# A change to a kernel

A Trainium2 kernel in Tile. Each change is traced through the code before it is run; then its result is given, and at the end why.

## The inputs

The reference program's inputs, by name, type and shape:

~~~text
x: float32 [32, 512, 512]
adj: int32 [512, 512]
L0_gnn_W: float32 [512, 256]
L0_gnn_a: float32 [2, 256, 1]
L1_gnn_Wq: float32 [512, 512]
L1_gnn_bq: float32 [512]
L1_gnn_Wk: float32 [512, 512]
L1_gnn_bk: float32 [512]
L1_gnn_Wv: float32 [512, 512]
L1_gnn_bv: float32 [512]
L1_gnn_Wo: float32 [512, 512]
L1_gnn_bo: float32 [512]
~~~

## The kernel

This version passes the check below.

~~~python
import math
from contextlib import ExitStack
import concourse.bass as bass
import concourse.tile as tile
from concourse import mybir
from concourse.masks import make_identity
from concourse._compat import with_exitstack
F32 = mybir.dt.float32
BF16 = mybir.dt.bfloat16
AF = mybir.ActivationFunctionType
ALU = mybir.AluOpType
P = 128
G = 32
EPS = 1e-5
ALPHA = 0.2
NEG = -1000000000.0
MASKED = -1e30
MIN_INIT = 3e38
@with_exitstack
def kernel_body(
    ctx: ExitStack,
    tc: tile.TileContext,
    x: bass.AP,
    xt: bass.AP,
    adj: bass.AP,
    w: bass.AP,
    wt: bass.AP,
    a: bass.AP,
    wqt: bass.AP,
    wkt: bass.AP,
    wvt: bass.AP,
    wot: bass.AP,
    bq: bass.AP,
    bk: bass.AP,
    bv: bass.AP,
    bo: bass.AP,
    out: bass.AP,
):
    nc = tc.nc
    def _prelu(out, in_, bias):
        nc.scalar.activation(out, in_, AF.Identity, bias=bias)
        nc.vector.scalar_tensor_tensor(out, out, ALPHA, out, ALU.mult, ALU.max)
    B, N, F = x.shape
    F1 = w.shape[1]
    H = 8
    D = F // H
    NB = N // P
    FC = F // P
    OC = F1 // P
    NP = H // 2
    SCALE = 1.0 / math.sqrt(D)
    assert math.frexp(SCALE)[0] == 0.5 and D == 64
    const = ctx.enter_context(tc.tile_pool(name="const", bufs=1))
    io = ctx.enter_context(tc.tile_pool(name="io", bufs=1))
    act = ctx.enter_context(tc.tile_pool(name="act", bufs=1))
    prob = ctx.enter_context(tc.tile_pool(name="prob", bufs=2))
    small = ctx.enter_context(tc.tile_pool(name="small", bufs=4))
    dram = ctx.enter_context(tc.tile_pool(name="dram", bufs=2, space=bass.MemoryType.DRAM))
    ps_s = ctx.enter_context(tc.tile_pool(name="ps_s", bufs=4, space=bass.MemoryType.PSUM))
    ps_m = ctx.enter_context(tc.tile_pool(name="ps_m", bufs=4, space=bass.MemoryType.PSUM))
    ctx.enter_context(tc.manual_schedule(engines={mybir.EngineType.PE, mybir.EngineType.SP}))
    ident = const.tile([P, P], F32, name="ident")
    make_identity(nc, ident)
    eps = const.tile([P, 1], F32, name="eps")
    nc.gpsimd.memset(eps, EPS)
    w_sb = const.tile([P, FC, 2 + F1], F32, name="w_sb")
    mask0 = const.tile([P, NB, N], BF16, name="mask0")
    mask0t = const.tile([P, NB, N], BF16, name="mask0t")
    mask1 = const.tile([P, NB, N], BF16, name="mask1")
    wq_sb = const.tile([P, FC, F], F32, name="wq_sb")
    wk_sb = const.tile([P, FC, F], F32, name="wk_sb")
    wv_sb = const.tile([P, FC, F], F32, name="wv_sb")
    wo_sb = const.tile([P, FC, F], F32, name="wo_sb")
    bq_sb = const.tile([P, FC], F32, name="bq_sb")
    bqs_sb = const.tile([P, FC], F32, name="bqs_sb")
    bk_sb = const.tile([P, FC], F32, name="bk_sb")
    bv_sb = const.tile([P, FC], F32, name="bv_sb")
    bo_sb = const.tile([P, F], F32, name="bo_sb")
    st = {}
    def load_xt(b):
        xt_sb = io.tile([P, FC, N], F32, name=f"xt_{b}", tag="xt")
        src = xt[b].rearrange("(c p) n -> p c n", p=P)
        if b == 0:
            for i in range(NB):
                rows = slice(i * P, (i + 1) * P)
                nc.sync.dma_start(xt_sb[:, :, rows], src[:, :, rows])
        else:
            nc.sync.dma_start(xt_sb, src)
        st["xt", b] = xt_sb
    def load_x(b):
        x_sb = io.tile([P, NB, F], F32, name=f"x_{b}", tag="x", bufs=3)
        nc.sync.dma_start(x_sb, x[b].rearrange("(c p) f -> p c f", p=P))
        st["x1", b] = x_sb
    nc.sync.dma_start(w_sb[:, :, 2:], w.rearrange("(c p) o -> p c o", p=P))
    wt_sb = prob.tile([P, OC, F], F32, name="wt_sb", tag="pt", bufs=1)
    nc.sync.dma_start(wt_sb, wt.rearrange("(c p) f -> p c f", p=P))
    a_sb = const.tile([P, OC, 2], F32, name="a_sb")
    nc.sync.dma_start(a_sb, a)
    load_xt(0)
    adj_sb = prob.tile([P, NB, N], adj.dtype, name="adj_sb", tag="t", bufs=2)
    nc.sync.dma_start(adj_sb, adj.rearrange("(c p) n -> p c n", p=P))
    load_x(0)
    for dst, src in ((wq_sb, wqt), (wk_sb, wkt), (wv_sb, wvt)):
        nc.sync.dma_start(dst, src.rearrange("(c p) d -> p c d", p=P))
    adjp_sb = prob.tile([P, NB, N], adj.dtype, name="adjp_sb", tag="t", bufs=2)
    for g in range(4):
        nc.sync.dma_start(
            adjp_sb[g * G : (g + 1) * G],
            adj[g * P : (g + 1) * P].rearrange("(i q) n -> q i n", q=G),
        )
    nc.sync.dma_start(wo_sb, wot.rearrange("(c p) d -> p c d", p=P))
    nc.gpsimd.dma_start(bq_sb, bq)
    nc.gpsimd.dma_start(bk_sb, bk)
    with nc.allow_non_contiguous_dma(reason="512 numbers, once"):
        nc.gpsimd.dma_start(bv_sb, bv.rearrange("(c p) -> p c", p=P))
    nc.gpsimd.dma_start(bo_sb, bo.partition_broadcast(P))
    pa = ps_m.tile([P, FC, 2], F32, name="pa", tag="m")
    for c in range(FC):
        for o in range(OC):
            nc.tensor.matmul(
                pa[:, c, :],
                wt_sb[:, o, c * P : (c + 1) * P],
                a_sb[:, o, :],
                start=(o == 0),
                stop=(o == OC - 1),
            )
    nc.vector.tensor_copy(w_sb[:, :, :2], pa)
    def masks0():
        maskf = prob.tile([P, NB, N], F32, name="maskf", tag="et", bufs=1)
        for c in range(NB):
            nc.vector.tensor_scalar(
                maskf[:, c, :], adj_sb[:, c, :], -1.0, -NEG, ALU.add, ALU.mult
            )
            nc.vector.tensor_copy(mask0[:, c, :], maskf[:, c, :])
        for j in range(NB):
            pm = ps_m.tile([P, N], F32, name=f"pm_{j}", tag="m")
            for i in range(NB):
                nc.tensor.transpose(
                    pm[:, i * P : (i + 1) * P], maskf[:, i, j * P : (j + 1) * P], ident
                )
            nc.vector.tensor_copy(mask0t[:, j, :], pm)
    def masks1():
        for c in range(NB):
            nc.vector.tensor_scalar(
                mask1[:, c, :].rearrange("p (g i q) -> p i g q", g=4, i=NB),
                adjp_sb[:, c, :].rearrange("p (i g q) -> p i g q", g=4, i=NB),
                0.0,
                MASKED,
                ALU.is_equal,
                ALU.mult,
            )
        nc.vector.tensor_scalar(bqs_sb, bq_sb, SCALE, None, ALU.mult)
    def matmul_f(ps, lhs, rhs):
        for c in range(FC):
            nc.tensor.matmul(ps, lhs(c), rhs(c), start=(c == 0), stop=(c == FC - 1))
    def psum(name):
        return ps_m.tile([P, N], F32, name=name, tag="m")
    def layernorm(z, name, tiles=range(NB)):
        lo, hi = tiles[0], tiles[-1] + 1
        stats = small.tile([P, NB, 6], F32, name=f"stats_{name}", tag="stats")
        mv = small.tile([P, NB, 2], F32, name=f"mv_{name}", tag="mv")
        for i in tiles:
            nc.vector.bn_stats(stats[:, i, :], z[:, i, :])
            nc.vector.bn_aggr(mv[:, i, :], stats[:, i, :])
        rstd = small.tile([P, NB], F32, name=f"rstd_{name}", tag="rstd")
        nc.scalar.activation(rstd[:, lo:hi], mv[:, lo:hi, 1], AF.Sqrt, bias=eps)
        nc.vector.reciprocal(rstd[:, lo:hi], rstd[:, lo:hi])
        for i in tiles:
            nc.vector.tensor_scalar(
                z[:, i, :],
                z[:, i, :],
                mv[:, i, 0:1],
                rstd[:, i : i + 1],
                ALU.subtract,
                ALU.mult,
            )
    def minus_max(out, scores, mask, least):
        nc.vector.tensor_tensor_reduce(
            out=out,
            in0=scores,
            in1=mask,
            scale=-1.0,
            scalar=MIN_INIT,
            op0=ALU.add,
            op1=ALU.min,
            accum_out=least,
        )
    def transpose_blocks(t, i, src):
        nc.vector.transpose(
            t[:, :, :, i, :].rearrange("p r c q -> p c r q"),
            src.rearrange("p (c r k) -> p c r k", r=4, k=G),
        )
    def move_one(dst, t):
        for g in range(4):
            for r in range(4):
                nc.sync.dma_start(
                    dst[r * G : (r + 1) * G, g], t[g * G : (g + 1) * G, r]
                )
    def move_pair(dst, t):
        for g in range(4):
            for r in range(4):
                nc.sync.dma_start(
                    dst[r * G : (r + 1) * G, g], t[g * G : (g + 1) * G, r]
                )
    def row_of(column, ps):
        for i in range(NB):
            nc.tensor.transpose(
                ps[:, i * P : (i + 1) * P], column(i).to_broadcast([P, P]), ident
            )
    def l0_project(b, i):
        if i == 0:
            h_sb = act.tile([P, NB, F1 + 3], F32, name=f"h_{b}", tag="h")
            nc.gpsimd.memset(h_sb[:, :, F1 + 2 :], 1.0)
            st["h", b] = h_sb
        xt_sb, h_sb, z = st["xt", b], st["h", b], st["x1", b]
        ph = ps_m.tile([P, 2 + F1], F32, name=f"ph_{b}_{i}", tag="m")
        matmul_f(ph, lambda c: xt_sb[:, c, i * P : (i + 1) * P], lambda c: w_sb[:, c, :])
        nc.scalar.copy(h_sb[:, i, : F1 + 2], ph)
        nc.gpsimd.tensor_tensor(
            z[:, i, F1:], z[:, i, F1:], h_sb[:, i, 2 : F1 + 2], ALU.add
        )
    def l0_maxima(b):
        h_sb = st["h", b]
        pn = psum(f"pn_{b}")
        row_of(lambda i: h_sb[:, i, 1:2], pn)
        least = small.tile([P, NB], F32, name=f"least0_{b}", tag="least0", bufs=2)
        for i in range(NB):
            e = prob.tile([P, N], F32, name=f"e_{b}_{i}", tag="p", bufs=6)
            _prelu(e, pn, h_sb[:, i, 0:1])
            minus_max(e, e, mask0[:, i, :], least[:, i : i + 1])
        pself = psum(f"pself_{b}")
        row_of(lambda i: h_sb[:, i, 0:1], pself)
        et = prob.tile([P, NB, N], F32, name=f"et_{b}", tag="et", bufs=1)
        for j in range(NB):
            _prelu(et[:, j, :], pself, h_sb[:, j, 1:2])
            nc.gpsimd.tensor_tensor(et[:, j, :], et[:, j, :], mask0t[:, j, :], ALU.add)
        st["l0", b] = et, least
    def l0_weights(b):
        et, least = st["l0", b]
        pl = psum(f"pl_{b}")
        row_of(lambda i: least[:, i : i + 1], pl)
        for j in range(NB):
            nc.vector.tensor_tensor(et[:, j, :], et[:, j, :], pl, ALU.add)
            nc.scalar.activation(et[:, j, :], et[:, j, :], AF.Exp)
    def l0_values(b, i):
        h_sb, z = st["h", b], st["x1", b]
        et, _ = st["l0", b]
        po = ps_m.tile([P, F1 + 1], F32, name=f"po_{b}_{i}", tag="m")
        for j in range(NB):
            nc.tensor.matmul(
                po,
                et[:, j, i * P : (i + 1) * P],
                h_sb[:, j, 2:],
                start=(j == 0),
                stop=(j == NB - 1),
            )
        inv = small.tile([P, 1], F32, name=f"inv0_{b}_{i}", tag="inv0", bufs=2)
        nc.vector.reciprocal(inv, po[:, F1:])
        nc.vector.scalar_tensor_tensor(
            z[:, i, :F1], po[:, :F1], inv, z[:, i, :F1], ALU.mult, ALU.add
        )
    def l0_end(b):
        z = st["x1", b]
        layernorm(z, f"0_{b}")
        t = prob.tile([P, 4, FC, NB, G], F32, name=f"x1t_b_{b}", tag="et", bufs=1)
        for i in range(NB):
            transpose_blocks(t, i, z[:, i, :])
        x1t = act.tile([P, 4, FC, NB, G], F32, name=f"x1t_{b}", tag="x1t", bufs=2)
        move_one(x1t, t)
        st["x1t", b] = x1t
    def l0_end_first():
        z = st["x1", 0]
        for i in range(NB):
            layernorm(z, f"0_0_{i}", [i])
        for i in range(NB):
            l0_project(1, i)
        x1t = act.tile([P, 4, FC, NB, G], F32, name="x1t_0", tag="x1t", bufs=2)
        for i in range(NB):
            px = psum(f"px_{i}")
            for c in range(FC):
                cols = slice(c * P, (c + 1) * P)
                nc.tensor.transpose(px[:, cols], z[:, i, cols], ident)
            nc.scalar.copy(
                x1t[:, :, :, i, :].rearrange("p g c q -> p c g q"),
                px.rearrange("p (c g q) -> p c g q", c=FC, g=4),
            )
        st["x1t", 0] = x1t
    def add_bias(b):
        z = st["x1", b]
        for i in range(NB):
            nc.gpsimd.tensor_tensor(z[:, i, :], z[:, i, :], bo_sb, ALU.add)
    def project(b, hp, what):
        x1t = st["x1t", b]
        cols = slice(hp * P, (hp + 1) * P)
        w_t = wq_sb if what == "q" else wk_sb
        ps = psum(f"p{what}_{b}_{hp}")
        matmul_f(
            ps,
            lambda c: w_t[:, c, cols],
            lambda c: x1t[:, :, c].rearrange("p g i q -> p g (i q)"),
        )
        t = act.tile([P, N], F32, name=f"{what}_{b}_{hp}", tag=what, bufs=2)
        if what == "q":
            nc.scalar.activation(
                t, ps, AF.Identity, bias=bqs_sb[:, hp : hp + 1], scale=SCALE
            )
        else:
            nc.scalar.activation(t, ps, AF.Identity, bias=bk_sb[:, hp : hp + 1])
        st[what, b, hp] = t
    def project_v(b, i):
        x1t = st["x1t", b]
        v = act.tile([P, F], F32, name=f"v_{b}_{i}", tag="v", bufs=6)
        ps = psum(f"pv_{b}_{i}")
        matmul_f(
            ps,
            lambda c: x1t[:, i, c].rearrange("p i q -> p (i q)"),
            lambda c: wv_sb[:, c, :],
        )
        nc.scalar.copy(v, ps)
        st["v", b, i] = v
    def head_scores(b, hp, i):
        q, k = st["q", b, hp], st["k", b, hp]
        if i == 0:
            st["t", b, hp] = prob.tile(
                [P, 4, 2, FC, NB, G], F32, name=f"t_{b}_{hp}", tag="t", bufs=2
            )
            st["tot", b, hp] = small.tile(
                [P, 2, NB], F32, name=f"tot_{b}_{hp}", tag="total", bufs=3
            )
        t, total = st["t", b, hp], st["tot", b, hp]
        pss = []
        for j in range(2):
            rows = slice(j * D, (j + 1) * D)
            ps = ps_s.tile([P, N], F32, name=f"ps_{b}_{hp}_{i}_{j}", tag="s")
            nc.tensor.matmul(
                ps, q[rows, i * P : (i + 1) * P], k[rows, :], start=True, stop=True
            )
            pss.append(ps)
        pp = []
        for j in range(2):
            name = f"{b}_{hp}_{i}_{j}"
            p = prob.tile([P, N], F32, name=f"p_{name}", tag="p", bufs=6)
            least = small.tile([P, 1], F32, name=f"least_{name}", tag="least", bufs=6)
            minus_max(p, pss[j], mask1[:, i, :], least)
            nc.scalar.activation(
                p, p, AF.Exp, bias=least, scale=-1.0, accum_out=total[:, j, i : i + 1]
            )
            pp.append(p)
        for j in range(2):
            transpose_blocks(t[:, :, j], i, pp[j])
        if i == NB - 1:
            nc.vector.reciprocal(total, total)
            d = dram.tile([2, P, NB], F32, name=f"d_tot_{b}_{hp}", tag="dtot")
            nc.sync.dma_start(d.rearrange("j p i -> p j i"), total)
            inv = act.tile([P, P, NB], F32, name=f"inv_{b}_{hp}", tag="inv", bufs=2)
            for j in range(2):
                nc.gpsimd.dma_start(
                    inv[j * D : (j + 1) * D], d[j].partition_broadcast(D)
                )
            st["inv", b, hp] = inv
            pt = prob.tile([P, 4, 2, FC, NB, G], F32, name=f"pt_{b}_{hp}", tag="pt", bufs=1)
            move_pair(pt, st.pop(("t", b, hp)))
            st["pt", b, hp] = pt
    def head_values(b, hp, bank=None):
        pt, inv = st.pop(("pt", b, hp)), st.pop(("inv", b, hp))
        po = (bank or psum)(f"pav_{b}_{hp}")
        for c in range(NB):
            for j in range(2):
                head = 2 * hp + j
                nc.tensor.matmul(
                    po[j * D : (j + 1) * D, :],
                    st["v", b, c][:, head * D : (head + 1) * D],
                    pt[:, :, j, c, :, :].rearrange("p g i q -> p g (i q)"),
                    start=(c == 0),
                    stop=(c == NB - 1),
                )
        if b < B - 1:
            ot = act.tile([P, N], F32, name=f"ot_{b}_{hp}", tag="ot", bufs=6)
        else:
            if hp == 0:
                st["last"] = act.tile([P, FC, N], F32, name="ot_last", tag="x1t", bufs=2)
            ot = st["last"][:, hp, :]
        nc.vector.tensor_tensor(
            ot.rearrange("p (g i q) -> p g i q", g=4, i=NB),
            po.rearrange("p (g i q) -> p g i q", g=4, i=NB),
            inv.rearrange("p (g q) i -> p g i q", g=4),
            ALU.mult,
        )
        st["ot", b, hp] = ot
    def finish(b, i, chunks=range(FC)):
        if 0 in chunks:
            st["pf", b, i] = psum(f"pf_{b}_{i}")
        ps, z = st["pf", b, i], st["x1", b]
        for c in chunks:
            nc.tensor.matmul(
                ps,
                st["ot", b, c][:, i * P : (i + 1) * P],
                wo_sb[:, c, :],
                start=(c == 0),
                stop=(c == FC - 1),
            )
        if FC - 1 not in chunks:
            return
        nc.vector.tensor_tensor(z[:, i, :], ps, z[:, i, :], ALU.add)
        o = out[b].rearrange("(c p) f -> p c f", p=P)
        if b == B - 1:
            layernorm(z, f"1_{b}_{i}", [i])
            nc.sync.dma_start(o[:, i, :], z[:, i, :])
        elif i == NB - 1:
            layernorm(z, f"1_{b}")
            nc.sync.dma_start(o, z)
    def qk(b, hp):
        project(b, hp, "q")
        project(b, hp, "k")
    for i in range(NB):
        l0_project(0, i)
    load_xt(1)
    load_x(1)
    masks0()
    l0_maxima(0)
    l0_weights(0)
    for i in range(NB):
        l0_values(0, i)
    l0_end_first()
    masks1()
    qk(0, 0)
    project_v(0, 0)
    project_v(0, 1)
    pb = psum("pb")
    matmul_f(pb, lambda c: bv_sb[:, c : c + 1].to_broadcast([P, P]), lambda c: wo_sb[:, c, :])
    nc.vector.tensor_tensor(bo_sb, pb, bo_sb, ALU.add)
    add_bias(0)
    before = None
    for b in range(B - 1):
        for hp in range(NP):
            head_scores(b, hp, 0)
            head_scores(b, hp, 1)
            if hp == 0 and b > 0:
                for i in range(NB):
                    l0_project(b + 1, i)
            elif hp == 1:
                l0_weights(b + 1)
                project_v(b, 3)
                if b > 0:
                    finish(b - 1, 0)
            elif hp == 2 and b > 0:
                finish(b - 1, 1)
                finish(b - 1, 2)
            elif hp == 3:
                qk(b + 1, 0)
            head_scores(b, hp, 2)
            head_scores(b, hp, 3)
            if hp == 1 and b + 2 < B:
                load_xt(b + 2)
            if hp == 3 and b + 2 < B:
                load_x(b + 2)
            if before is not None:
                head_values(*before)
            before = (b, hp)
            if hp == 0:
                l0_maxima(b + 1)
                qk(b, 1)
                project_v(b, 2)
            elif hp == 1:
                l0_values(b + 1, 0)
                l0_values(b + 1, 1)
                qk(b, 2)
                l0_values(b + 1, 2)
                l0_values(b + 1, 3)
                l0_end(b + 1)
                add_bias(b + 1)
            elif hp == 2:
                qk(b, 3)
                if b > 0:
                    finish(b - 1, 3)
            else:
                project_v(b + 1, 0)
                project_v(b + 1, 1)
    b = B - 1
    def scores(hp, i):
        head_scores(b, hp, i)
        head_scores(b, hp, i + 1)
    scores(0, 0)
    qk(b, 1)
    scores(0, 2)
    head_values(b - 1, NP - 1)
    project_v(b, 2)
    scores(1, 0)
    project_v(b, 3)
    qk(b, 2)
    scores(1, 2)
    head_values(b, 0)
    qk(b, 3)
    finish(b - 1, 0)
    scores(2, 0)
    finish(b - 1, 1)
    scores(2, 2)
    head_values(b, 1)
    scores(3, 0)
    finish(b - 1, 2)
    scores(3, 2)
    finish(b - 1, 3)
    head_values(b, 2)
    for i in range(NB):
        finish(b, i, range(FC - 1))
    head_values(b, 3, lambda name: ps_s.tile([P, N], F32, name=name, tag="s"))
    for i in range(NB):
        finish(b, i, [FC - 1])
def kernel(
    x,
    adj,
    L0_gnn_W,
    L0_gnn_a,
    L1_gnn_Wq,
    L1_gnn_bq,
    L1_gnn_Wk,
    L1_gnn_bk,
    L1_gnn_Wv,
    L1_gnn_bv,
    L1_gnn_Wo,
    L1_gnn_bo,
):
    import numpy as np
    import concourse.bacc as bacc
    from concourse.bass_utils import run_bass_kernel_spmd
    x, adj, W, a, Wq, bq, Wk, bk, Wv, bv, Wo, bo = (
        np.asarray(v)
        for v in (
            x, adj, L0_gnn_W, L0_gnn_a, L1_gnn_Wq, L1_gnn_bq, L1_gnn_Wk, L1_gnn_bk,
            L1_gnn_Wv, L1_gnn_bv, L1_gnn_Wo, L1_gnn_bo,
        )
    )
    laid_out = {
        "x": x,
        "xt": x.transpose(0, 2, 1),
        "adj": adj,
        "w": W,
        "wt": W.T,
        "a": a.reshape(2, -1, P).transpose(2, 1, 0),
        "wqt": Wq.T,
        "wkt": Wk.T,
        "wvt": Wv.T,
        "wot": Wo.T,
        "bq": bq.reshape(-1, P).T,
        "bk": bk.reshape(-1, P).T,
        "bv": bv,
        "bo": bo,
    }
    nc = bacc.Bacc("TRN2", target_bir_lowering=False, num_devices=1)
    arrays, args = {}, []
    for name, v in laid_out.items():
        v = np.ascontiguousarray(v)
        arrays[f"in_{name}_dram"] = v
        args.append(
            nc.dram_tensor(
                f"in_{name}_dram", v.shape, mybir.dt.from_np(v.dtype), kind="ExternalInput"
            ).ap()
        )
    args.append(nc.dram_tensor("out_0_dram", x.shape, F32, kind="ExternalOutput").ap())
    with tile.TileContext(nc) as tc:
        kernel_body(tc, *args)
    r = run_bass_kernel_spmd(nc, [arrays], core_ids=[0])
    return r.results[0]["out_0_dram"]
~~~

## The check

Each version is built for the chip and then run in the instruction-level simulator with its race detector on. The run must end, and the outputs must be finite and agree with the reference within bounds. A version can fail by a data race, a semaphore race, a deadlock, NaN or inf, wrong values, a read of memory that it has not written, or a refusal by the build. The simulator fills memory that was never written with NaN and refuses most reads of bytes that still belong to an earlier tile. Tile gives a tile its slot at its first write; tiles of one tag take their slots in the order in which the code first writes them, while other ready work may be reordered; a deadlock over slots is found when the kernel is built.

## Change 1, to the kernel above

~~~diff
--- before.py
+++ after.py
@@ -78,7 +78,7 @@
     bo_sb = const.tile([P, F], F32, name="bo_sb")
     st = {}
     def load_xt(b):
-        xt_sb = io.tile([P, FC, N], F32, name=f"xt_{b}", tag="xt")
+        xt_sb = prob.tile([P, FC, N], F32, name=f"xt_{b}", tag="et", bufs=1)
         src = xt[b].rearrange("(c p) n -> p c n", p=P)
         if b == 0:
             for i in range(NB):
@@ -92,17 +92,18 @@
         nc.sync.dma_start(x_sb, x[b].rearrange("(c p) f -> p c f", p=P))
         st["x1", b] = x_sb
     nc.sync.dma_start(w_sb[:, :, 2:], w.rearrange("(c p) o -> p c o", p=P))
-    wt_sb = prob.tile([P, OC, F], F32, name="wt_sb", tag="pt", bufs=1)
+    first = prob.tile([P, 8 * F], F32, name="first", tag="pt", bufs=1)
+    wt_sb = first[:, : OC * F].rearrange("p (c f) -> p c f", c=OC)
     nc.sync.dma_start(wt_sb, wt.rearrange("(c p) f -> p c f", p=P))
     a_sb = const.tile([P, OC, 2], F32, name="a_sb")
     nc.sync.dma_start(a_sb, a)
     load_xt(0)
-    adj_sb = prob.tile([P, NB, N], adj.dtype, name="adj_sb", tag="t", bufs=2)
+    adj_sb = prob.tile([P, NB, N], adj.dtype, name="adj_sb", tag="t", bufs=1)
     nc.sync.dma_start(adj_sb, adj.rearrange("(c p) n -> p c n", p=P))
     load_x(0)
     for dst, src in ((wq_sb, wqt), (wk_sb, wkt), (wv_sb, wvt)):
         nc.sync.dma_start(dst, src.rearrange("(c p) d -> p c d", p=P))
-    adjp_sb = prob.tile([P, NB, N], adj.dtype, name="adjp_sb", tag="t", bufs=2)
+    adjp_sb = act.tile([P, NB, N], adj.dtype, name="adjp_sb", tag="x1t", bufs=2)
     for g in range(4):
         nc.sync.dma_start(
             adjp_sb[g * G : (g + 1) * G],
@@ -126,7 +127,7 @@
             )
     nc.vector.tensor_copy(w_sb[:, :, :2], pa)
     def masks0():
-        maskf = prob.tile([P, NB, N], F32, name="maskf", tag="et", bufs=1)
+        maskf = first[:, 4 * F :].rearrange("p (c n) -> p c n", c=NB)
         for c in range(NB):
             nc.vector.tensor_scalar(
                 maskf[:, c, :], adj_sb[:, c, :], -1.0, -NEG, ALU.add, ALU.mult
@@ -272,8 +273,6 @@
         z = st["x1", 0]
         for i in range(NB):
             layernorm(z, f"0_0_{i}", [i])
-        for i in range(NB):
-            l0_project(1, i)
         x1t = act.tile([P, 4, FC, NB, G], F32, name="x1t_0", tag="x1t", bufs=2)
         for i in range(NB):
             px = psum(f"px_{i}")
@@ -285,6 +284,8 @@
                 px.rearrange("p (c g q) -> p c g q", c=FC, g=4),
             )
         st["x1t", 0] = x1t
+        for i in range(NB):
+            l0_project(1, i)
     def add_bias(b):
         z = st["x1", b]
         for i in range(NB):
@@ -322,7 +323,7 @@
         q, k = st["q", b, hp], st["k", b, hp]
         if i == 0:
             st["t", b, hp] = prob.tile(
-                [P, 4, 2, FC, NB, G], F32, name=f"t_{b}_{hp}", tag="t", bufs=2
+                [P, 4, 2, FC, NB, G], F32, name=f"t_{b}_{hp}", tag="t", bufs=1
             )
             st["tot", b, hp] = small.tile(
                 [P, 2, NB], F32, name=f"tot_{b}_{hp}", tag="total", bufs=3
@@ -414,13 +415,13 @@
         project(b, hp, "k")
     for i in range(NB):
         l0_project(0, i)
-    load_xt(1)
     load_x(1)
     masks0()
     l0_maxima(0)
     l0_weights(0)
     for i in range(NB):
         l0_values(0, i)
+    load_xt(1)
     l0_end_first()
     masks1()
     qk(0, 0)
@@ -450,7 +451,7 @@
                 qk(b + 1, 0)
             head_scores(b, hp, 2)
             head_scores(b, hp, 3)
-            if hp == 1 and b + 2 < B:
+            if hp == 2 and b + 2 < B:
                 load_xt(b + 2)
             if hp == 3 and b + 2 < B:
                 load_x(b + 2)
~~~

### Trace

1. The diff, hunk by hunk.
   - `load_xt`: xt tiles leave `io` tag "xt" for `prob` tag "et", bufs=1.
   - `wt_sb` becomes a view of a new tile `first`, `[P, 8*F]`, tag "pt", bufs=1.
   - `adj_sb`: tag "t" drops to bufs=1. `adjp_sb` moves to `act` tag "x1t", bufs=2.
   - `maskf` becomes the view `first[:, 4*F:]`.
   - `l0_end_first`: the four `l0_project(1, i)` calls move behind the px transposes.
   - `head_scores`: `t_{b}_{hp}` drops to bufs=1.
   - Top level: `load_xt(1)` moves behind `l0_values(0, i)`.
   - Loop: `load_xt(b + 2)` moves from hp 1 to hp 2.

2. Shapes. `assert ... D == 64` with H = 8 gives F = 512 and FC = 4. `x1t` is `[P, 4, FC, NB, G]`, filled from px of N columns split as `c=FC, g=4`, so N = 512 and NB = 4. The add of `z[:, i, F1:]` with `h_sb[:, i, 2 : F1 + 2]` needs F - F1 = F1, so F1 = 256 and OC = 2.

3. Do the views of `first` overlap or miss bytes? `wt_sb` covers elements 0..1023 and `maskf` 2048..4095, which splits as 4 x 512. Elements 1024..2047 are never written, and no line reads them. The wt DMA writes the first view before the pa matmuls. `tensor_scalar` writes each `maskf[:, c, :]` before the copy and transposes. Both views stay F32 in SBUF, with the same engines as before. `first` takes 16384 bytes per partition, and pt is 4*2*4*4*32*4 = 16384 as well. The views are consistent.

4. Space. The "xt" slot of 4*512*4 = 8192 bytes is gone, and one 16384-byte "t" slot is gone. "et" and "pt" keep their sizes. For a 4-byte adj, `adjp_sb` is 8192 bytes, equal to an x1t tile. Total use falls.

5. Tag "et", one slot, in first-write order: xt_0, et_0, xt_1, et_1, x1t_b_1, xt_2, et_2, and so on. Can et_0 wait for something behind it? It needs the PE reads in `l0_project(0, 0..3)`, all written before `l0_maxima(0)`. Then `load_xt(1)` waits on SP for the last read of et_0, in `l0_values(0, 3)`. Those matmuls stand before it and need no SP work behind it: wq, wo, x_0, x_1 and adjp were all issued earlier. No cycle at the start.

6. Who fills xt_1 before it is read? `l0_project(1, 0)` runs inside `l0_end_first`, which is called after `load_xt(1)`, so `st["xt", 1]` exists and the DMA precedes the matmul. The projection also needs the single "h" slot, whose last h_0 reads are in `l0_values(0, i)`, before it. The px transposes read `x1_0`, while the moved projections add into `x1_1`, so the swap crosses no data. et_1 starts in `l0_maxima(1)`, after every xt_1 read.

7. Middle trip, b = 1, assuming B > 3. At hp 0, `l0_project(2, i)` reads xt_2, loaded at b = 0, hp 2. Then `l0_maxima(2)` writes et_2. At hp 1 `l0_values(2, i)` finishes et_2, and `l0_end(2)` writes x1t_b_2, which `move_one` reads on SP. At hp 2 `load_xt(3)` takes the slot. Had the load stayed at hp 1, it would have stood before `l0_values` and `l0_end`, so the move to hp 2 puts it behind the last user. When b + 2 = B the load is skipped, and no later projection needs it.

8. Does the et load on SP wait for data still in flight? `move_one` is 16 DMAs reading t, and the Trainium skill's page on DMA says two DMAs on the same queue are not ordered and that the completion semaphore gives the order. Tile tracks accesses of the x1t_b tile and generates its release and the waits, so the xt load is held until those reads complete. A plain queue-order argument would not have been enough here.

9. Tag "t", one slot. Let k count head pairs. t_{k+1} is first written by the Vector transpose of `head_scores(k+1, 0)`, and it needs `move_pair` of k complete. That move needs the single "pt" slot, free only after PE finishes `head_values(k-1)`. Could `head_values(k-1)` be behind something that waits for t_{k+1}? In the loop, iteration k writes `head_scores` 0..3, then `head_values(*before)` for k-1. Scores of k+1 belong to the next iteration. PE is in manual order and reaches the value matmuls first.

10. First trips by hand. t_0_0 needs adj_sb released, read by `masks0`. pt_0_0 needs `first` released, whose last reads are the pm transposes. t_0_1 waits for move 0, which is free to run. Move 1 waits for `head_values(0,0)` in iteration 1, which needs pt_0_0, inv_0_0 and v tiles. v_0_3 is projected at hp 1 before it. t_0_2 then waits for move 1. Each wait points back in the work, except that move 1 is written ahead of the `head_values(0,0)` it waits for; it blocks SP, not PE.

11. Does a blocked move on SP hold data that `head_values(k-1)` needs? SP behind move k holds `load_xt`, `load_x`, output stores, the `d` stores of later pairs and later moves. `head_values(k-1)` needs only move k-1 and inv k-1, whose reciprocal, `d` store and gpsimd loads precede move k. `qk(b+1, 0)` at hp 3 needs `move_one(b+1)` from hp 1, which is ahead of move (b,2). xt_{b+1} stands on SP after move (b-1,2) and before move (b-1,3). `l0_project(b+1, i)` in iteration (b,0) needs it; move (b-1,2) requires `head_values(b-1, 1)`, already on PE in iteration (b-1,2). This closes too.

12. Could the "p" slots (6) jam because transposes into t wait longer? p tiles of k+1 wait for move k, hence for `head_values(k-1)`, which precedes the k+1 scores on PE. Scores of k need only move k-1 and `head_values(k-2)`, earlier still. The four `ps_s` banks drain after them.

13. Last batch. `scores(0, 2)` then `head_values(b - 1, 3)`, `scores(1, ...)` then `head_values(b, 0)`, `scores(2, ...)` then `head_values(b, 1)`, `scores(3, ...)` then `head_values(b, 2)`. The pattern of step 9 holds. `finish(b - 1, 3)` before `head_values(b, 2)` issues a store behind move 3, but its matmuls and add do not wait for SP.

14. Tag "x1t", two slots: adjp_sb, x1t_0, x1t_1, and onward. adjp is written by four DMAs covering partitions 0..127 and read by `masks1`, before the loop. x1t_0 takes the second slot. x1t_1 in `l0_end(1)` needs adjp released, which is done. x1t_2 at b = 1, hp 1 needs x1t_0, last read by `qk(0, 3)` or `project_v(0, 3)` in batch 0. `ot_last` in `head_values(B-1, 0)` needs the slot of batch B-2, also finished, while x1t_{B-1} stays for `qk(b, 3)`. No third live tile.

15. Weighing. Every new sharing ends the old tile's life before its successor needs it, without a wait loop. The riskiest access is the t_{k+1} transpose with one "t" slot behind a blocked `move_pair`; `head_values(*before)` at the end of each iteration closes it. The second is `load_xt(b + 2)` in "et", closed by its place at hp 2 after `l0_end(b + 1)`. The forecast is a pass.

Verdict before the run: it passes the check (chance of passing: 90 in 100).

### Result

The version passed the check.

## Why change 1 passed

A near version deadlocked:

~~~text
DeadlockException: Deadlock detected!
Tile h_1_312 (needed by I-313, InstMemset from kernel.py::211) is waiting for a slot of tag 'h' of pool 'act' (bufs=1); all of that tag's slots are held by h_0_137.
Tile et_0_226 (needed by I-227, InstActivation from kernel.py::233) is waiting for a slot of tag 'et' of pool 'prob' (bufs=1); all of that tag's slots are held by xt_1_167.
If the tiles on a line above must be live at the same time, raise bufs= for their tag or give some of them another tag.
  line 560, in kernel: with tile.TileContext(nc) as tc:
~~~

From that version to this one:

~~~diff
--- before.py
+++ after.py
@@ -38,4 +38,7 @@
 ):
     nc = tc.nc
+    def _prelu(out, in_, bias):
+        nc.scalar.activation(out, in_, AF.Identity, bias=bias)
+        nc.vector.scalar_tensor_tensor(out, out, ALPHA, out, ALU.mult, ALU.max)
     B, N, F = x.shape
     F1 = w.shape[1]
@@ -225,5 +228,5 @@
         for i in range(NB):
             e = prob.tile([P, N], F32, name=f"e_{b}_{i}", tag="p", bufs=6)
-            nc.scalar.activation(e, pn, AF.Prelu, bias=h_sb[:, i, 0:1], alpha=ALPHA)
+            _prelu(e, pn, h_sb[:, i, 0:1])
             minus_max(e, e, mask0[:, i, :], least[:, i : i + 1])
         pself = psum(f"pself_{b}")
@@ -231,7 +234,5 @@
         et = prob.tile([P, NB, N], F32, name=f"et_{b}", tag="et", bufs=1)
         for j in range(NB):
-            nc.scalar.activation(
-                et[:, j, :], pself, AF.Prelu, bias=h_sb[:, j, 1:2], alpha=ALPHA
-            )
+            _prelu(et[:, j, :], pself, h_sb[:, j, 1:2])
             nc.gpsimd.tensor_tensor(et[:, j, :], et[:, j, :], mask0t[:, j, :], ALU.add)
         st["l0", b] = et, least
@@ -273,6 +274,4 @@
         for i in range(NB):
             layernorm(z, f"0_0_{i}", [i])
-        for i in range(NB):
-            l0_project(1, i)
         x1t = act.tile([P, 4, FC, NB, G], F32, name="x1t_0", tag="x1t", bufs=2)
         for i in range(NB):
@@ -286,4 +285,6 @@
             )
         st["x1t", 0] = x1t
+        for i in range(NB):
+            l0_project(1, i)
     def add_bias(b):
         z = st["x1", b]
@@ -415,5 +416,4 @@
     for i in range(NB):
         l0_project(0, i)
-    load_xt(1)
     load_x(1)
     masks0()
@@ -422,4 +422,5 @@
     for i in range(NB):
         l0_values(0, i)
+    load_xt(1)
     l0_end_first()
     masks1()
~~~

The easiest place to break is the start, where `xt`, `et` and later `x1t_b` tiles share the single slot of tag "et". The order must be xt_0, et_0, xt_1. `load_xt(1)` after the `l0_values(0, i)` loop keeps it.

The near version had `load_xt(1)` before `masks0()`, so xt_1 was first written ahead of et_0. Its message shows both blocked edges: et_0, at an `InstActivation`, waits for the slot held by xt_1; h_1, at an `InstMemset`, waits for the single "h" slot held by h_0. The code supplies the rest. xt_1 is released only after the matmuls of `l0_project(1, i)`, and PE, in manual order, reaches those only after the matmuls of `l0_values(0, i)`, which read et_0. That closes the ring. h_0 is also released only after `l0_values(0, i)`, so h_1 is stuck behind the same et_0; the projection matmuls themselves write PSUM and do not need h_1.

Here et_0 and h_0 both have their last reads before `load_xt(1)` and the projections of batch 1. The deciding rule is given with the check: one tag's tiles are first written in code order. The two held slots come from the message. The same ordering holds later: `load_xt(b + 2)` at hp 2 stands behind `l0_end(b + 1)` at hp 1. The passing kernel before the change was protected by a separate `io` tag "xt".

On a chip. No chip run of this version is shown, and a pass in the simulator leaves that open.

The trace in hindsight. Steps 5 and 6 decided it: et_0 finishes before `load_xt(1)`, and the last h_0 reads precede `l0_project(1, i)`. Step 15 ranked the "t" slot as riskiest; the near run shows the "et" order at the start breaking.

Step 11: "needs only move k-1 and inv k-1" is false. `head_values` also reads `st["v", b, c]`, which for b > 0 depends on `move_one` on SP. That move is issued before these pairs, so the conclusion stands.

Step 12: "need only move k-1 and `head_values(k-2)`" is false. Scores also read q and k from `qk`, whose matmuls stand earlier on PE and whose tiles ScalarE writes.

The pass settles the doubts about the "t", "pt", "x1t" and "p" slots for the tested shapes.

To carry over. When tiles of different roles are moved onto a one-slot tag, list their first writes in code order and check that each holder's last reader needs neither the next tile of that tag, nor an instruction ahead of it on its own engine that reads that tile, nor another one-slot tile that waits on it.
